# A change to a kernel

A Trainium2 kernel in raw Bass. Each change is traced through the code before it is run; then its result is given, and at the end why.

## The inputs

From the reference program:

~~~python
kernel_name = 'mk_xattn_seq_d1_seqx_r2_da25b8'
~~~

The reference program's inputs, by name, type and shape:

~~~text
x: float32 [4, 2048, 512]
ctx_1024: float32 [4, 77, 512]
mask_BxSxS2_bk1: bool [4, 2048, 77]
L0_xattn_wq: float32 [512, 512]
L0_xattn_wk: float32 [512, 512]
L0_xattn_wv: float32 [512, 512]
L0_xattn_wo: float32 [512, 512]
L0_xattn_gamma: float32 [512]
L0_xattn_beta: float32 [512]
~~~

## The kernel

This version passes the check below.

~~~python
import numpy as np
import concourse.bass as bass
from concourse import mybir
from contextlib import ExitStack
P = 128
NB, LQ, D, H, HD, LK = 4, 2048, 512, 16, 32, 77
KT = D // P
T = NB * LQ // P
NBLK = T // 4
TB = LQ // P
GW = 4 * LK
NG = 4
HH = H // 2
U = T // 2
SCALE = float(np.float32(1.0) / np.sqrt(np.float32(HD)))
EPS = 1e-5
MASKED = -3.0e38
XR = 2
NX = 4
YS = 2
def cross_attention_layernorm(nc, x, xT, ctxT, mask, wq, wk, wv, wo, gamma, beta, out):
    f32, f32r, bf16, u8 = mybir.dt.float32, mybir.dt.float32r, mybir.dt.bfloat16, mybir.dt.uint8
    ALU = mybir.AluOpType
    ACT = mybir.ActivationFunctionType
    AX = mybir.AxisListType
    x_v = x.rearrange("(t p) d -> t p d", p=P)
    out_v = out.rearrange("(t p) d -> t p d", p=P)
    def w_v(w):
        return w.rearrange("(k p) n -> p k n", p=P)
    ctx = ExitStack()
    with ctx:
        def sb(name, shape, dt=f32):
            return ctx.enter_context(nc.sbuf_tensor(name, shape, dt))
        def sem(name):
            return ctx.enter_context(nc.semaphore(name))
        wqh = sb("wqh", [P, KT, D], f32r)
        wql = sb("wql", [P, KT, D], f32r)
        woh = sb("woh", [P, KT, D], f32r)
        wol = sb("wol", [P, KT, D], f32r)
        kh = sb("kh", [P, NG, NB, GW], f32r)
        kl = sb("kl", [P, NG, NB, GW], f32r)
        vs = sb("vs", [LK, NB, D])
        msk = sb("msk", [P, 2, TB * LK], u8)
        mb = sb("mb", [P, 2, TB, LK], bf16)
        poison = sb("poison", [P, T])
        pf = sb("pf", [P, 2, TB])
        gam = sb("gam", [P, D])
        bet = sb("bet", [P, D])
        ident = sb("ident", [P, P])
        mhalf = sb("mhalf", [P, 1])
        xraw = sb("xraw", [P, NX, D])
        xh = sb("xh", [P, 2, KT, D], f32r)
        xl = sb("xl", [P, 2, KT, D], f32r)
        pr = sb("pr", [P, 2, H, LK])
        nm = sb("nm", [P, 2, H])
        sm = sb("sm", [P, 2, H])
        rec = sb("rec", [P, 2, H])
        ptr = sb("ptr", [LK, H, 2 * P])
        ah = sb("ah", [P, NG, 2 * P], f32r)
        al = sb("al", [P, NG, 2 * P], f32r)
        xres = sb("xres", [P, XR, D])
        st = sb("st", [P, 2, 6])
        mv = sb("mv", [P, 2, 2])
        rs = sb("rs", [P, 2, 3])
        ql0 = sb("ql0", [P, NG, D], f32r)
        with ExitStack() as start:
            def early(name, shape):
                return start.enter_context(nc.sbuf_tensor(name, shape, f32))
            wk_sb = early("wk_sb", [P, KT, D])
            wraw = early("wraw", [P, KT, D])
            wv_sb = early("wv_sb", [P, KT, D])
            ctx_sb = early("ctx_sb", [P, KT, NB * LK])
        qh0 = sb("qh0", [P, NG, D], f32r)
        qh1 = sb("qh1", [P, NG, D], f32r)
        ql1 = sb("ql1", [P, NG, D], f32r)
        z = sb("z", [P, 2, D])
        y = sb("y", [P, YS, D])
        qh, ql = (qh0, qh1), (ql0, ql1)
        bank = [ctx.enter_context(nc.psum_tensor(f"bank{i}", [P, 512], f32)) for i in range(8)]
        SB, PTB, AVB, MB = bank[0:2], bank[2:4], bank[4:6], bank[6:8]
        d_k = [sem(f"d_k{k}") for k in range(KT)]
        d_wv, d_wq, d_wo = (sem(n) for n in ("d_wv", "d_wq", "d_wo"))
        d_msk, d_gb = [sem(f"d_msk{i}") for i in range(2)], sem("d_gb")
        d_xt = [sem(f"d_xt{i}") for i in range(NX)]
        d_xr = [sem(f"d_xr{i}") for i in range(XR)]
        d_y = [sem(f"d_y{i}") for i in range(YS)]
        p_k, p_v, p_q, p_s, p_tp, p_pv, p_o = (
            sem(n) for n in ("p_k", "p_v", "p_q", "p_s", "p_tp", "p_pv", "p_o"))
        a_w, a_k, a_v, a_xh, a_qh, a_pt, a_exp, a_ah = (
            sem(n) for n in ("a_w", "a_k", "a_v", "a_xh", "a_qh", "a_pt", "a_exp", "a_ah"))
        v_z, v_w, v_k, v_mb, v_pf, v_ps, v_ql, v_st, v_max, v_sum, v_rec, v_norm, v_al, v_res, v_bs, v_bn, v_y = (
            sem(n) for n in ("v_z", "v_w", "v_k", "v_mb", "v_pf", "v_ps", "v_ql", "v_st", "v_max", "v_sum", "v_rec",
                             "v_norm", "v_al", "v_res", "v_bs", "v_bn", "v_y"))
        g_z, g_id, g_xl, g_c, g_ap, g_y = (
            sem(n) for n in ("g_z", "g_id", "g_xl", "g_c", "g_ap", "g_y"))
        def rstd_count(t):
            return 5 * min(t, T - 2) + 3 * max(t - T + 2, 0) + 3
        misc = [("q", i) for i in range(4)]
        for t in range(T + 3):
            misc += [("q", t + 4)] if t + 4 < T else []
            misc += [("o", t - 3)] if t >= 3 else []
        place = {use: n for n, use in enumerate(misc)}
        def misc_bank(use):
            return MB[place[use] % 2]
        def misc_free(pe, use):
            n = place[use] - 2
            if n < 0:
                return
            kind, i = misc[n]
            reader = {"q": v_ql, "o": v_res}[kind]
            pe.wait_ge(reader, i + 1)
        block = ctx.enter_context(nc.Block())
        @block.sync
        def _(sp):
            for k in range(KT):
                sp.dma_start(ctx_sb[:, k, :], ctxT[:, k, :]).then_inc(d_k[k], 16)
                sp.dma_start(wk_sb[:, k, :], w_v(wk)[:, k, :]).then_inc(d_k[k], 16)
            def load_slice(n):
                if n >= NX:
                    sp.wait_ge(g_xl, n - NX + 1)
                sp.dma_start(xraw[:, n % NX, :], xT[n // KT, :, n % KT, :]).then_inc(d_xt[n % NX], 16)
            def load_res(t):
                if t >= XR:
                    sp.wait_ge(v_res, t - XR + 1)
                sp.dma_start(xres[:, t % XR], x_v[t]).then_inc(d_xr[t % XR], 16)
            for n in range(4):
                load_slice(n)
            sp.dma_start(wraw[:], w_v(wq)).then_inc(d_wq, 16)
            sp.dma_start(wv_sb[:], w_v(wv)).then_inc(d_wv, 16)
            def load_mask(b):
                if b >= 2:
                    sp.wait_ge(v_ps, b - 1)
                sp.dma_start(msk[:, b % 2], mask[:, b * TB * LK:(b + 1) * TB * LK]).then_inc(d_msk[b % 2], 16)
            load_mask(0)
            for n in range(4, 8):
                load_slice(n)
            sp.wait_ge(v_w, 1)
            sp.dma_start(wraw[:], w_v(wo)).then_inc(d_wo, 16)
            for t in range(XR):
                load_res(t)
            sp.dma_start(gam[:], gamma.partition_broadcast(P)).then_inc(d_gb, 16)
            sp.dma_start(bet[:], beta.partition_broadcast(P)).then_inc(d_gb, 16)
            load_mask(1)
            for n in range(8, 11):
                load_slice(n)
            for t in range(T + 4):
                if t + 11 < 4 * NBLK:
                    load_slice(t + 11)
                if t in (TB, 2 * TB):
                    load_mask(t // TB + 1)
                if t >= 4:
                    o = t - 4
                    if o + XR < T:
                        load_res(o + XR)
                    if o < T - 2:
                        sp.wait_ge(g_y, o + 1)
                    else:
                        sp.wait_ge(v_y, 3 * (o - T + 3))
                    sp.dma_start(out_v[o], y[:, o % YS]).then_inc(d_y[o % YS], 16)
            for i in range(YS):
                sp.wait_ge(d_y[i], 16 * len(range(i, T, YS)))
        @block.tensor
        def _(pe):
            for k in range(KT):
                pe.wait_ge(d_k[k], 32)
                for g in range(NG):
                    mm = nc.tensor.matmul(bank[g][:, 0:NB * LK], wk_sb[:, k, g * P:(g + 1) * P], ctx_sb[:, k, :],
                                          start=(k == 0), stop=(k == KT - 1))
                    if k == KT - 1:
                        mm.then_inc(p_k, 1)
            def project_v(b):
                for k in range(KT):
                    last = nc.tensor.matmul(AVB[b % 2][0:LK, :], ctx_sb[:, k, b * LK:(b + 1) * LK], wv_sb[:, k, :],
                                            start=(k == 0), stop=(k == KT - 1))
                last.then_inc(p_v, 1)
            def project_q(i):
                blk, m = i // 4, i % 4
                misc_free(pe, ("q", i))
                pe.wait_ge(g_xl, 4 * (blk + 1))
                o = misc_bank(("q", i))
                n = 0
                for k in range(KT):
                    for w, s in ((wqh, xh), (wqh, xl), (wql, xh)):
                        last = nc.tensor.matmul(o[:], w[:, k, m * P:(m + 1) * P], s[:, blk % 2, k, :],
                                                start=(n == 0), stop=(n == 3 * KT - 1))
                        n += 1
                last.then_inc(p_q, 1)
            def scores(t, groups):
                blk, r = t // 4, t % 4
                for g in groups:
                    i = NG * t + g
                    pe.wait_ge(v_ql, 4 * blk + g + 1)
                    if i >= 2:
                        pe.wait_ge(v_st, i - 1)
                    o = SB[i % 2][:, 0:GW]
                    for n, (w, s) in enumerate(((qh, kh), (qh, kl), (ql, kh))):
                        last = nc.tensor.matmul(o, w[blk % 2][:, g, r * P:(r + 1) * P], s[:, g, t // TB, :],
                                                start=(n == 0), stop=(n == 2))
                    last.then_inc(p_s, 1)
            def transpose_p(t, half):
                pe.wait_ge(v_norm, 2 * t + half + 1)
                for G in (2 * half, 2 * half + 1):
                    i = 4 * t + G
                    if i >= 2:
                        pe.wait_ge(a_pt, i - 1)
                    for j in range(4):
                        last = nc.tensor.transpose(PTB[i % 2][0:LK, j * P:(j + 1) * P], pr[:, t % 2, 4 * G + j, :],
                                                   ident[:])
                    last.then_inc(p_tp, 1)
            def weigh_v(u):
                b = 2 * u // TB
                for p in range(2):
                    pe.wait_ge(a_pt, 8 * u + 4 + 2 * p + 2)
                    if u >= 1:
                        pe.wait_ge(v_al, 2 * (u - 1) + p + 1)
                    for g in (2 * p, 2 * p + 1):
                        for j in range(4):
                            h = 4 * g + j
                            last = nc.tensor.matmul(
                                AVB[p][HD * j:HD * (j + 1), (g % 2) * 2 * P:(g % 2 + 1) * 2 * P],
                                vs[:, b, h * HD:(h + 1) * HD], ptr[:, h, :], start=True, stop=True)
                    last.then_inc(p_pv, 1)
            def project_o(t):
                u, r = t // 2, t % 2
                misc_free(pe, ("o", t))
                o = misc_bank(("o", t))
                n = 0
                for k in range(KT):
                    if k % 2 == 0:
                        pe.wait_ge(v_al, 2 * u + k // 2 + 1)
                    for w, s in ((ah, woh), (ah, wol), (al, woh)):
                        last = nc.tensor.matmul(o[:], w[:, k, r * P:(r + 1) * P], s[:, k, :],
                                                start=(n == 0), stop=(n == 3 * KT - 1))
                        n += 1
                last.then_inc(p_o, 1)
            pe.wait_ge(a_w, 1)
            pe.wait_ge(v_w, 1)
            for i in range(4):
                project_q(i)
            pe.wait_ge(d_wv, 16)
            for b in range(NB):
                if b >= 2:
                    pe.wait_ge(a_v, b - 1)
                project_v(b)
            pe.wait_ge(v_k, 16)
            pe.wait_ge(g_id, 2)
            for t in range(T + 3):
                if t < T:
                    scores(t, (0, 1))
                if 1 <= t <= T:
                    transpose_p(t - 1, 0)
                if t + 4 < T:
                    project_q(t + 4)
                if t < T:
                    scores(t, (2, 3))
                if 1 <= t <= T:
                    transpose_p(t - 1, 1)
                if t == 3:
                    pe.wait_ge(a_w, 2)
                    pe.wait_ge(v_w, 2)
                if t >= 3:
                    project_o(t - 3)
                if 2 <= t <= T and t % 2 == 0:
                    if t == 2:
                        pe.wait_ge(a_v, NB)
                    weigh_v(t // 2 - 1)
        @block.scalar
        def _(act):
            def keep(dst, src):
                return nc.scalar.activation(dst, src, ACT.Copy)
            def keep_x(n):
                act.wait_ge(d_xt[n % NX], 16 * (n // NX + 1))
                if n // KT >= 2:
                    act.wait_ge(p_q, 4 * (n // KT - 1))
                keep(xh[:, n // KT % 2, n % KT, :], xraw[:, n % NX, :]).then_inc(a_xh, 1)
            for n in range(4):
                keep_x(n)
            act.wait_ge(v_z, 1)
            act.wait_ge(d_wq, 16)
            keep(wqh[:], wraw[:]).then_inc(a_w, 1)
            for g in range(NG):
                act.wait_ge(p_k, g + 1)
                for j in range(4):
                    rows = slice(32 * j, 32 * j + 32)
                    keep(kh[rows, g, :, j * LK:(j + 1) * LK],
                         bank[g][rows, 0:NB * LK].rearrange("p (b k) -> p b k", b=NB)).then_inc(a_k, 1)
            for n in range(4, 8):
                keep_x(n)
            def keep_q(i):
                blk, m = i // 4, i % 4
                act.wait_ge(p_q, i + 1)
                if i == 0:
                    act.wait_ge(p_k, NG)
                if i == 4:
                    act.wait_ge(v_w, 2)
                if blk >= 2:
                    act.wait_ge(p_s, 4 * NG * (blk - 1))
                keep(qh[blk % 2][:, m, :], misc_bank(("q", i))[:]).then_inc(a_qh, 1)
            def keep_pt(t, G):
                i = 4 * t + G
                u = t // 2
                act.wait_ge(p_tp, i + 1)
                if u >= 1:
                    act.wait_ge(p_pv, 2 * (u - 1) + G // 2 + 1)
                keep(ptr[:, 4 * G:4 * G + 4, (t % 2) * P:(t % 2 + 1) * P],
                     PTB[i % 2][0:LK, :].rearrange("p (h q) -> p h q", h=4)).then_inc(a_pt, 1)
            def exps(t, half):
                act.wait_ge(v_max, 2 * t + half + 1)
                for h in range(HH * half, HH * half + HH):
                    s = pr[:, t % 2, h, :]
                    last = nc.scalar.activation(s, s, ACT.Exp, bias=nm[:, t % 2, h:h + 1], scale=1.0)
                last.then_inc(a_exp, 1)
            def keep_a(u, p):
                act.wait_ge(p_pv, 2 * u + p + 1)
                if u >= 1:
                    act.wait_ge(p_o, 2 * u)
                keep(ah[:, 2 * p:2 * p + 2, :], AVB[p][:].rearrange("p (g q) -> p g q", g=2)).then_inc(a_ah, 1)
            for i in range(4):
                keep_q(i)
            for b in range(NB):
                act.wait_ge(p_v, b + 1)
                keep(vs[:, b], AVB[b % 2][0:LK, :]).then_inc(a_v, 1)
            for t in range(T + 3):
                if t >= 3 and t % 2 == 1:
                    keep_a((t - 3) // 2, 0)
                    keep_a((t - 3) // 2, 1)
                if 1 <= t <= T:
                    keep_pt(t - 1, 0)
                    keep_pt(t - 1, 1)
                if t < T:
                    exps(t, 0)
                if t == 0:
                    act.wait_ge(d_wo, 16)
                    keep(woh[:], wraw[:]).then_inc(a_w, 1)
                if t + 4 < T:
                    keep_q(t + 4)
                if t + 8 < 4 * NBLK:
                    keep_x(t + 8)
                if 1 <= t <= T:
                    keep_pt(t - 1, 2)
                    keep_pt(t - 1, 3)
                if t < T:
                    exps(t, 1)
        @block.vector
        def _(dve):
            nc.vector.memset(kh[:].bitcast(f32), 0.0).then_inc(v_z, 1)
            dve.wait_ge(a_w, 1)
            nc.vector.tensor_tensor(wql[:], wraw[:], wqh[:].bitcast(f32), ALU.subtract).then_inc(v_w, 1)
            dve.wait_ge(g_z, 1)
            for g in range(NG):
                for j in range(4):
                    rows = slice(32 * j, 32 * j + 32)
                    dve.wait_ge(a_k, 4 * g + j + 1)
                    nc.vector.tensor_tensor(kl[rows, g, :, j * LK:(j + 1) * LK],
                                            bank[g][rows, 0:NB * LK].rearrange("p (b k) -> p b k", b=NB),
                                            kh[rows, g, :, j * LK:(j + 1) * LK].bitcast(f32),
                                            ALU.subtract).then_inc(v_k, 1)
            def mask_bias(b):
                dve.wait_ge(d_msk[b % 2], 16 * (b // 2 + 1))
                nc.vector.tensor_scalar(mb[:, b % 2].rearrange("p t k -> p (t k)"), msk[:, b % 2],
                                        MASKED, None, ALU.mult).then_inc(v_mb, 1)
            def mask_all(b):
                ts = slice(b * TB, (b + 1) * TB)
                nc.vector.tensor_reduce(pf[:, 0], msk[:, b % 2].rearrange("p (t k) -> p t k", k=LK), AX.X,
                                        ALU.min).then_inc(v_pf, 1)
                dve.wait_ge(v_pf, 2 * b + 1)
                nc.vector.tensor_scalar(pf[:, 1], pf[:, 0], MASKED, 10.0, ALU.mult, ALU.mult).then_inc(v_pf, 1)
                dve.wait_ge(v_pf, 2 * b + 2)
                nc.vector.tensor_tensor(poison[:, ts], pf[:, 1], pf[:, 1], ALU.subtract).then_inc(v_ps, 1)
            def low_q(i):
                blk, m = i // 4, i % 4
                dve.wait_ge(a_qh, i + 1)
                nc.vector.tensor_tensor(ql[blk % 2][:, m, :], misc_bank(("q", i))[:],
                                        qh[blk % 2][:, m, :].bitcast(f32), ALU.subtract).then_inc(v_ql, 1)
            def mask_max(t, half):
                if half == 0:
                    dve.wait_ge(v_mb, t // TB + 1)
                if t >= 2:
                    dve.wait_ge(p_tp, 4 * (t - 2) + 2 * half + 2)
                for g in (2 * half, 2 * half + 1):
                    i = NG * t + g
                    dve.wait_ge(p_s, i + 1)
                    nc.vector.scalar_tensor_tensor(
                        out=pr[:, t % 2, 4 * g:4 * g + 4, :], in0=SB[i % 2][:, 0:GW].rearrange("p (h k) -> p h k", h=4),
                        scalar=SCALE, in1=mb[:, t // TB % 2, t % TB, :].unsqueeze(1).broadcast_to([P, 4, LK]),
                        op0=ALU.mult, op1=ALU.add).then_inc(v_st, 1)
                dve.wait_ge(v_st, NG * t + 2 * half + 2)
                nc.vector.tensor_reduce(nm[:, t % 2, HH * half:HH * half + HH], pr[:, t % 2, HH * half:HH * half + HH, :],
                                        AX.X, ALU.max, negate=True).then_inc(v_max, 1)
            def normalise(t, half):
                hs = slice(HH * half, HH * half + HH)
                n = 2 * t + half + 1
                dve.wait_ge(a_exp, n)
                nc.vector.tensor_reduce(sm[:, t % 2, hs], pr[:, t % 2, hs, :], AX.X, ALU.add).then_inc(v_sum, 1)
                dve.wait_ge(v_sum, n)
                nc.vector.reciprocal(rec[:, t % 2, hs], sm[:, t % 2, hs]).then_inc(v_rec, 1)
                dve.wait_ge(v_rec, n)
                nc.vector.tensor_tensor(pr[:, t % 2, hs, :], pr[:, t % 2, hs, :],
                                        rec[:, t % 2, hs].unsqueeze(2).broadcast_to([P, HH, LK]),
                                        ALU.mult).then_inc(v_norm, 1)
            def low_a(u, p):
                dve.wait_ge(a_ah, 2 * u + p + 1)
                nc.vector.tensor_tensor(al[:, 2 * p:2 * p + 2, :], AVB[p][:].rearrange("p (g q) -> p g q", g=2),
                                        ah[:, 2 * p:2 * p + 2, :].bitcast(f32), ALU.subtract).then_inc(v_al, 1)
            def residual(t):
                dve.wait_ge(p_o, t + 1)
                dve.wait_ge(d_xr[t % XR], 16 * (t // XR + 1))
                if 2 <= t < T:
                    dve.wait_ge(g_ap, min(t - 1, T - 2))
                nc.vector.tensor_tensor(z[:, t % 2], misc_bank(("o", t))[:], xres[:, t % XR, :],
                                        ALU.add).then_inc(v_res, 1)
                dve.wait_ge(v_res, t + 1)
                nc.vector.bn_stats(st[:, t % 2], z[:, t % 2]).then_inc(v_bs, 1)
                dve.wait_ge(v_bs, t + 1)
                nc.vector.bn_aggr(mv[:, t % 2], st[:, t % 2]).then_inc(v_bn, 1)
                if t >= T - 2:
                    w, n = t % YS, 3 * (t - T + 2)
                    dve.wait_ge(g_c, rstd_count(t))
                    dve.wait_ge(d_y[w], 16 * (t // YS))
                    nc.vector.tensor_scalar(y[:, w], z[:, t % 2], rs[:, t % 2, 2:3], rs[:, t % 2, 1:2],
                                            ALU.add, ALU.mult).then_inc(v_y, 1)
                    dve.wait_ge(v_y, n + 1)
                    nc.vector.tensor_tensor(y[:, w], y[:, w], gam[:], ALU.mult).then_inc(v_y, 1)
                    dve.wait_ge(v_y, n + 2)
                    nc.vector.tensor_tensor(y[:, w], y[:, w], bet[:], ALU.add).then_inc(v_y, 1)
            mask_bias(0)
            for i in range(4):
                low_q(i)
            for t in range(T + 4):
                if t < T:
                    mask_max(t, 0)
                if t >= 3 and t % 2 == 1 and (t - 3) // 2 < U:
                    low_a((t - 3) // 2, 0)
                    low_a((t - 3) // 2, 1)
                if 1 <= t <= T:
                    normalise(t - 1, 1)
                if t == 0:
                    dve.wait_ge(a_w, 2)
                    nc.vector.tensor_tensor(wol[:], wraw[:], woh[:].bitcast(f32), ALU.subtract).then_inc(v_w, 1)
                if t >= 4:
                    residual(t - 4)
                if t + 4 < T:
                    low_q(t + 4)
                if t % TB == 8 and t // TB + 1 < NB:
                    mask_bias(t // TB + 1)
                if t < T:
                    mask_max(t, 1)
                if t % TB == 2 and t < T:
                    mask_all(t // TB)
                if t < T:
                    normalise(t, 0)
        @block.gpsimd
        def _(pool):
            nc.gpsimd.memset(kl[:].bitcast(f32), 0.0).then_inc(g_z, 1)
            nc.gpsimd.memset(mhalf[:], -0.5)
            nc.gpsimd.memset(ident[:], 0.0).then_inc(g_id, 1)
            pool.wait_ge(g_id, 1)
            nc.gpsimd.affine_select(out=ident[:], in_=ident[:], compare_op=ALU.not_equal, fill=1.0, base=0,
                                    pattern=[[-1, P]], channel_multiplier=1).then_inc(g_id, 1)
            def low_x(n):
                pool.wait_ge(a_xh, n + 1)
                if n // KT >= 2:
                    pool.wait_ge(p_q, 4 * (n // KT - 1))
                nc.gpsimd.tensor_tensor(xl[:, n // KT % 2, n % KT, :], xraw[:, n % NX, :],
                                        xh[:, n // KT % 2, n % KT, :].bitcast(f32), ALU.subtract).then_inc(g_xl, 1)
            for n in range(8):
                low_x(n)
            pool.wait_ge(d_gb, 32)
            for t in range(T + 4):
                if t + 8 < 4 * NBLK:
                    low_x(t + 8)
                if t < 4:
                    continue
                o = t - 4
                e, w = o % 2, o % YS
                pool.wait_ge(v_ps, o // TB + 1)
                pool.wait_ge(v_bn, o + 1)
                nc.gpsimd.tensor_scalar(rs[:, e, 0:1], mv[:, e, 1:2], EPS, poison[:, o:o + 1], ALU.add,
                                        ALU.add).then_inc(g_c, 1)
                nc.gpsimd.tensor_scalar(rs[:, e, 2:3], mv[:, e, 0:1], -1.0, 1.0, ALU.mult,
                                        ALU.mult).then_inc(g_c, 1)
                pool.wait_ge(g_c, rstd_count(o) - 1)
                nc.gpsimd.tensor_tensor(rs[:, e, 1:2], rs[:, e, 0:1], mhalf[:], ALU.pow).then_inc(g_c, 1)
                if o >= T - 2:
                    continue
                pool.wait_ge(g_c, rstd_count(o))
                if o >= YS:
                    pool.wait_ge(d_y[w], 16 * (o // YS))
                nc.gpsimd.tensor_scalar(y[:, w], z[:, e], rs[:, e, 2:3], rs[:, e, 1:2],
                                        ALU.add, ALU.mult).then_inc(g_ap, 1)
                pool.wait_ge(g_ap, o + 1)
                nc.gpsimd.tensor_tensor(y[:, w], y[:, w], gam[:], ALU.mult).then_inc(g_c, 2)
                pool.wait_ge(g_c, rstd_count(o) + 2)
                nc.gpsimd.tensor_tensor(y[:, w], y[:, w], bet[:], ALU.add).then_inc(g_y, 1)
def kernel(x, ctx_1024, mask_BxSxS2_bk1, L0_xattn_wq, L0_xattn_wk, L0_xattn_wv, L0_xattn_wo,
           L0_xattn_gamma, L0_xattn_beta):
    import concourse.bacc as bacc
    from concourse.bass_utils import run_bass_kernel_spmd
    nc = bacc.Bacc("TRN2", target_bir_lowering=False, num_devices=1, dynamic_dma_scratch_size=1024)
    c = np.ascontiguousarray
    x2 = np.asarray(x).reshape(NB * LQ, D)
    arrays = {
        "x": c(x2),
        "xT": c(x2.reshape(NBLK, 512, KT, P).transpose(0, 3, 2, 1)),
        "ctxT": c(np.asarray(ctx_1024).reshape(NB * LK, KT, P).transpose(2, 1, 0)),
        "mask": c(np.asarray(mask_BxSxS2_bk1).reshape(T, P, LK).transpose(1, 0, 2).reshape(P, T * LK)),
        "wq": c(L0_xattn_wq), "wk": c(L0_xattn_wk), "wv": c(L0_xattn_wv), "wo": c(L0_xattn_wo),
        "gamma": c(L0_xattn_gamma), "beta": c(L0_xattn_beta),
    }
    args = [nc.dram_tensor(n, a.shape, mybir.dt.from_np(a.dtype), kind="ExternalInput").ap() for n, a in arrays.items()]
    out = nc.dram_tensor("out", [NB * LQ, D], mybir.dt.float32, kind="ExternalOutput").ap()
    cross_attention_layernorm(nc, *args, out)
    r = run_bass_kernel_spmd(nc, [arrays], core_ids=[0])
    return r.results[0]["out"].reshape(NB, LQ, D)
~~~

## The check

Each version is built for the chip and then run in the instruction-level simulator with its race detector on. The run must end, and the outputs must be finite and agree with the reference within bounds. A version can fail by a data race, a semaphore race, a deadlock, NaN or inf, wrong values, a read of memory that it has not written, or a refusal by the build. The simulator fills memory that was never written with NaN and refuses most reads of bytes that still belong to an earlier tile. The race detector takes semaphore waits and drains, with what follows from them, as order. Queue order serves between TensorE's matmuls and transposes, except in the row-tile case below; on another engine it does not order a compute instruction's write after an earlier compute instruction's read, whatever the distance. It also counts as data races, when nothing orders them, two engines on one PSUM bank and 32-partition quadrant, reads included; two matmuls from different row tiles of one tiling mode into one bank and quadrant; and two Pool instructions in which different Q7 cores both read or both write the same 16 partitions, the cores being counted from each operand's start partition. A wait on an engine's compute instruction covers its earlier compute instructions. Most reads of SBUF or PSUM bytes last written under another tensor's name are refused, padding included.

## Change 1, to the kernel above

~~~diff
--- before.py
+++ after.py
@@ -88,13 +88,11 @@
             sem(n) for n in ("p_k", "p_v", "p_q", "p_s", "p_tp", "p_pv", "p_o"))
         a_w, a_k, a_v, a_xh, a_qh, a_pt, a_exp, a_ah = (
             sem(n) for n in ("a_w", "a_k", "a_v", "a_xh", "a_qh", "a_pt", "a_exp", "a_ah"))
-        v_z, v_w, v_k, v_mb, v_pf, v_ps, v_ql, v_st, v_max, v_sum, v_rec, v_norm, v_al, v_res, v_bs, v_bn, v_y = (
+        v_z, v_w, v_k, v_mb, v_pf, v_ps, v_ql, v_st, v_max, v_sum, v_rec, v_al, v_res, v_bs, v_bn, v_ap, v_y = (
             sem(n) for n in ("v_z", "v_w", "v_k", "v_mb", "v_pf", "v_ps", "v_ql", "v_st", "v_max", "v_sum", "v_rec",
-                             "v_norm", "v_al", "v_res", "v_bs", "v_bn", "v_y"))
-        g_z, g_id, g_xl, g_c, g_ap, g_y = (
-            sem(n) for n in ("g_z", "g_id", "g_xl", "g_c", "g_ap", "g_y"))
-        def rstd_count(t):
-            return 5 * min(t, T - 2) + 3 * max(t - T + 2, 0) + 3
+                             "v_al", "v_res", "v_bs", "v_bn", "v_ap", "v_y"))
+        g_z, g_id, g_xl, g_norm, g_c, g_ap, g_y = (
+            sem(n) for n in ("g_z", "g_id", "g_xl", "g_norm", "g_c", "g_ap", "g_y"))
         misc = [("q", i) for i in range(4)]
         for t in range(T + 3):
             misc += [("q", t + 4)] if t + 4 < T else []
@@ -143,19 +141,19 @@
             load_mask(1)
             for n in range(8, 11):
                 load_slice(n)
-            for t in range(T + 4):
+            for t in range(T + 5):
                 if t + 11 < 4 * NBLK:
                     load_slice(t + 11)
                 if t in (TB, 2 * TB):
                     load_mask(t // TB + 1)
-                if t >= 4:
-                    o = t - 4
-                    if o + XR < T:
-                        load_res(o + XR)
+                if 4 <= t and t - 4 + XR < T:
+                    load_res(t - 4 + XR)
+                if t >= 5:
+                    o = t - 5
                     if o < T - 2:
                         sp.wait_ge(g_y, o + 1)
                     else:
-                        sp.wait_ge(v_y, 3 * (o - T + 3))
+                        sp.wait_ge(v_y, 2 * (o - T + 3))
                     sp.dma_start(out_v[o], y[:, o % YS]).then_inc(d_y[o % YS], 16)
             for i in range(YS):
                 sp.wait_ge(d_y[i], 16 * len(range(i, T, YS)))
@@ -198,7 +196,7 @@
                                                 start=(n == 0), stop=(n == 2))
                     last.then_inc(p_s, 1)
             def transpose_p(t, half):
-                pe.wait_ge(v_norm, 2 * t + half + 1)
+                pe.wait_ge(g_norm, 2 * t + half + 1)
                 for G in (2 * half, 2 * half + 1):
                     i = 4 * t + G
                     if i >= 2:
@@ -387,17 +385,13 @@
                 dve.wait_ge(v_st, NG * t + 2 * half + 2)
                 nc.vector.tensor_reduce(nm[:, t % 2, HH * half:HH * half + HH], pr[:, t % 2, HH * half:HH * half + HH, :],
                                         AX.X, ALU.max, negate=True).then_inc(v_max, 1)
-            def normalise(t, half):
+            def row_sums(t, half):
                 hs = slice(HH * half, HH * half + HH)
                 n = 2 * t + half + 1
                 dve.wait_ge(a_exp, n)
                 nc.vector.tensor_reduce(sm[:, t % 2, hs], pr[:, t % 2, hs, :], AX.X, ALU.add).then_inc(v_sum, 1)
                 dve.wait_ge(v_sum, n)
                 nc.vector.reciprocal(rec[:, t % 2, hs], sm[:, t % 2, hs]).then_inc(v_rec, 1)
-                dve.wait_ge(v_rec, n)
-                nc.vector.tensor_tensor(pr[:, t % 2, hs, :], pr[:, t % 2, hs, :],
-                                        rec[:, t % 2, hs].unsqueeze(2).broadcast_to([P, HH, LK]),
-                                        ALU.mult).then_inc(v_norm, 1)
             def low_a(u, p):
                 dve.wait_ge(a_ah, 2 * u + p + 1)
                 nc.vector.tensor_tensor(al[:, 2 * p:2 * p + 2, :], AVB[p][:].rearrange("p (g q) -> p g q", g=2),
@@ -405,50 +399,56 @@
             def residual(t):
                 dve.wait_ge(p_o, t + 1)
                 dve.wait_ge(d_xr[t % XR], 16 * (t // XR + 1))
-                if 2 <= t < T:
-                    dve.wait_ge(g_ap, min(t - 1, T - 2))
                 nc.vector.tensor_tensor(z[:, t % 2], misc_bank(("o", t))[:], xres[:, t % XR, :],
                                         ALU.add).then_inc(v_res, 1)
                 dve.wait_ge(v_res, t + 1)
                 nc.vector.bn_stats(st[:, t % 2], z[:, t % 2]).then_inc(v_bs, 1)
                 dve.wait_ge(v_bs, t + 1)
                 nc.vector.bn_aggr(mv[:, t % 2], st[:, t % 2]).then_inc(v_bn, 1)
-                if t >= T - 2:
-                    w, n = t % YS, 3 * (t - T + 2)
-                    dve.wait_ge(g_c, rstd_count(t))
-                    dve.wait_ge(d_y[w], 16 * (t // YS))
-                    nc.vector.tensor_scalar(y[:, w], z[:, t % 2], rs[:, t % 2, 2:3], rs[:, t % 2, 1:2],
-                                            ALU.add, ALU.mult).then_inc(v_y, 1)
-                    dve.wait_ge(v_y, n + 1)
-                    nc.vector.tensor_tensor(y[:, w], y[:, w], gam[:], ALU.mult).then_inc(v_y, 1)
-                    dve.wait_ge(v_y, n + 2)
-                    nc.vector.tensor_tensor(y[:, w], y[:, w], bet[:], ALU.add).then_inc(v_y, 1)
+            def standardise(o):
+                w = o % YS
+                dve.wait_ge(g_c, 3 * o + 3)
+                if o >= YS:
+                    dve.wait_ge(d_y[w], 16 * (o // YS))
+                nc.vector.tensor_scalar(y[:, w], z[:, o % 2], rs[:, o % 2, 2:3], rs[:, o % 2, 1:2],
+                                        ALU.add, ALU.mult).then_inc(v_ap, 1)
+            def gain_and_shift(o):
+                w, n = o % YS, 2 * (o - T + 2)
+                dve.wait_ge(v_ap, o + 1)
+                nc.vector.tensor_tensor(y[:, w], y[:, w], gam[:], ALU.mult).then_inc(v_y, 1)
+                dve.wait_ge(v_y, n + 1)
+                nc.vector.tensor_tensor(y[:, w], y[:, w], bet[:], ALU.add).then_inc(v_y, 1)
             mask_bias(0)
             for i in range(4):
                 low_q(i)
             for t in range(T + 4):
+                if 1 <= t <= T:
+                    row_sums(t - 1, 1)
                 if t < T:
                     mask_max(t, 0)
                 if t >= 3 and t % 2 == 1 and (t - 3) // 2 < U:
                     low_a((t - 3) // 2, 0)
                     low_a((t - 3) // 2, 1)
-                if 1 <= t <= T:
-                    normalise(t - 1, 1)
                 if t == 0:
                     dve.wait_ge(a_w, 2)
                     nc.vector.tensor_tensor(wol[:], wraw[:], woh[:].bitcast(f32), ALU.subtract).then_inc(v_w, 1)
+                if t >= 5:
+                    standardise(t - 5)
                 if t >= 4:
                     residual(t - 4)
+                if t == T + 3:
+                    gain_and_shift(T - 2)
+                if t < T:
+                    row_sums(t, 0)
+                    mask_max(t, 1)
                 if t + 4 < T:
                     low_q(t + 4)
                 if t % TB == 8 and t // TB + 1 < NB:
                     mask_bias(t // TB + 1)
-                if t < T:
-                    mask_max(t, 1)
                 if t % TB == 2 and t < T:
                     mask_all(t // TB)
-                if t < T:
-                    normalise(t, 0)
+            standardise(T - 1)
+            gain_and_shift(T - 1)
         @block.gpsimd
         def _(pool):
             nc.gpsimd.memset(kl[:].bitcast(f32), 0.0).then_inc(g_z, 1)
@@ -463,35 +463,44 @@
                     pool.wait_ge(p_q, 4 * (n // KT - 1))
                 nc.gpsimd.tensor_tensor(xl[:, n // KT % 2, n % KT, :], xraw[:, n % NX, :],
                                         xh[:, n // KT % 2, n % KT, :].bitcast(f32), ALU.subtract).then_inc(g_xl, 1)
-            for n in range(8):
-                low_x(n)
-            pool.wait_ge(d_gb, 32)
-            for t in range(T + 4):
-                if t + 8 < 4 * NBLK:
-                    low_x(t + 8)
-                if t < 4:
-                    continue
-                o = t - 4
-                e, w = o % 2, o % YS
+            def normalise(t, half):
+                hs = slice(HH * half, HH * half + HH)
+                n = 2 * t + half + 1
+                pool.wait_ge(v_rec, n)
+                nc.gpsimd.tensor_tensor(pr[:, t % 2, hs, :], pr[:, t % 2, hs, :],
+                                        rec[:, t % 2, hs].unsqueeze(2).broadcast_to([P, HH, LK]),
+                                        ALU.mult).then_inc(g_norm, 1)
+            def deviation(o):
+                e = o % 2
                 pool.wait_ge(v_ps, o // TB + 1)
                 pool.wait_ge(v_bn, o + 1)
                 nc.gpsimd.tensor_scalar(rs[:, e, 0:1], mv[:, e, 1:2], EPS, poison[:, o:o + 1], ALU.add,
                                         ALU.add).then_inc(g_c, 1)
                 nc.gpsimd.tensor_scalar(rs[:, e, 2:3], mv[:, e, 0:1], -1.0, 1.0, ALU.mult,
                                         ALU.mult).then_inc(g_c, 1)
-                pool.wait_ge(g_c, rstd_count(o) - 1)
+                pool.wait_ge(g_c, 3 * o + 1)
                 nc.gpsimd.tensor_tensor(rs[:, e, 1:2], rs[:, e, 0:1], mhalf[:], ALU.pow).then_inc(g_c, 1)
-                if o >= T - 2:
-                    continue
-                pool.wait_ge(g_c, rstd_count(o))
-                if o >= YS:
-                    pool.wait_ge(d_y[w], 16 * (o // YS))
-                nc.gpsimd.tensor_scalar(y[:, w], z[:, e], rs[:, e, 2:3], rs[:, e, 1:2],
-                                        ALU.add, ALU.mult).then_inc(g_ap, 1)
+            def gain_and_shift(o):
+                w = o % YS
+                pool.wait_ge(v_ap, o + 1)
+                nc.gpsimd.tensor_tensor(y[:, w], y[:, w], gam[:], ALU.mult).then_inc(g_ap, 1)
                 pool.wait_ge(g_ap, o + 1)
-                nc.gpsimd.tensor_tensor(y[:, w], y[:, w], gam[:], ALU.mult).then_inc(g_c, 2)
-                pool.wait_ge(g_c, rstd_count(o) + 2)
                 nc.gpsimd.tensor_tensor(y[:, w], y[:, w], bet[:], ALU.add).then_inc(g_y, 1)
+            for n in range(8):
+                low_x(n)
+            for t in range(T + 4):
+                if 1 <= t <= T:
+                    normalise(t - 1, 1)
+                if t + 8 < 4 * NBLK:
+                    low_x(t + 8)
+                if t >= 4:
+                    deviation(t - 4)
+                if t < T:
+                    normalise(t, 0)
+                if 5 <= t < T + 3:
+                    if t == 5:
+                        pool.wait_ge(d_gb, 32)
+                    gain_and_shift(t - 5)
 def kernel(x, ctx_1024, mask_BxSxS2_bk1, L0_xattn_wq, L0_xattn_wk, L0_xattn_wv, L0_xattn_wo,
            L0_xattn_gamma, L0_xattn_beta):
     import concourse.bacc as bacc
~~~

### Trace

1. Hunks in order.
 - Semaphores: `v_norm` and `rstd_count` go; `v_ap` and `g_norm` come.
 - SP: stores shift one trip (`range(T + 5)`, `o = t - 5`), `load_res` stays at `t >= 4`, and the last two stores wait `2 * (o - T + 3)`.
 - PE: `transpose_p` waits `g_norm`.
 - DVE: `normalise` shrinks to `row_sums` (`sm`, `rec`).
 - DVE: `residual` loses its `g_ap` wait and tail.
 - DVE: `standardise` (`z`, `rs` to `y`, `v_ap`) and `gain_and_shift` (`v_y`) are new, and the loop is reordered.
 - Pool: `normalise` (`pr`, `rec`), `deviation` (`mv`, `rs`, `poison`, `g_c` by 3) and `gain_and_shift` (`y`, `g_ap`, `g_y`); the `d_gb` wait moves to t=5.

2. Semaphore counts. `row_sums` runs (0,0), then (0,1), (1,0), and so on, so `v_rec` reaches n=2t+half+1 exactly. Pool's `normalise` runs in the same order, matching `g_norm` in `transpose_p`. Each `deviation` adds 3, so `3*o+3` is its end and `3*o+1` is the first instruction, which wrote `rs[...,0:1]`, the only fresh operand of the pow. `mhalf` precedes the awaited `g_id` memset. All increments of each of these semaphores come from one engine in program order.

3. `pr`. ACT writes it; DVE waits `a_exp`, sums, then does the reciprocal with `v_rec`. Pool waits `v_rec`, whose wait covers the earlier sum read, and so inherits `a_exp`. PE waits `g_norm` before transposing. The next writer, `mask_max(t, half)`, waits `p_tp >= 4*(t-2)+2*half+2`, which lies behind Pool's in-place write. Closed.

4. Could `rec` be overwritten while Pool still reads it? At t=2, half 0, `row_sums(2,0)` follows `mask_max(2,0)`, which waited `p_tp >= 2`; PE got there after `g_norm >= 1`, the end of `normalise(0,0)`. Half 1 waits `p_tp >= 4`, behind `g_norm >= 2`. The same chain orders the new `sm` write after the old reciprocal read, although DVE no longer waits `v_rec` itself. `nm` is also behind the ACT exps on this path.

5. Is `z` safe without the `g_ap` wait? Its reader is now DVE, and queue order does not order a write after a read.
 - `standardise(r-2)` is in trip r+3; `residual(r)` is in trip r+4.
 - Between them `residual(r-1)` executes `dve.wait_ge(v_res, t + 1)` on an addition issued after that `standardise`, which covers it. For r=2: `standardise(0)` at trip 5, `residual(1)` waits `v_res >= 2` at trip 5, `residual(2)` at trip 6.
 - At the end, `standardise(61)` is in trip 66, with `v_res >= 63` before `residual(63)` in trip 67.
 The `st` reuse is covered the same way.

6. `mv` and `rs`. `bn_aggr(o)` in trip o+4 overwrites what `deviation(o-2)` read; `standardise(o-2)` in trip o+3 waited `g_c >= 3*(o-2)+3`. `deviation(o)` overwrites `rs` read by `standardise(o-2)`; its `v_bn >= o+1` covers that DVE read, and through it Pool's own older pow read. `poison` waits `v_ps >= o//TB+1`, as needed.

7. `y`. `standardise(o)` waits `d_y[w] >= 16*(o//2)`, all earlier stores of the slot. Pool waits `v_ap >= o+1`, multiplies by `gam`, waits `g_ap`, adds `bet` with `g_y`. SP waits `g_y >= o+1`. Pool covers trips 5..66, so o=0..61. DVE takes 62 in trip 67 (`v_ap >= 63`, `v_y` to 2) and 63 after the loop (`v_y` to 4). SP waits 2 and 4, and its last trip 68 stores 63. Every tile is stored once.

8. Does DVE read `gam` and `bet` without a `d_gb` wait? `standardise(62)` waits `g_c >= 189`, produced by Pool in trip 66, after Pool's `d_gb >= 32` in trip 5. Ordered.

9. Overlay of the early tensors: `z` (4096 B) and the first 832 B of `y` lie over `ctx_sb` (4928 B). Their first writes come after `p_o >= 1`, behind all PE reads of `ctx_sb`. `ql1` over `wv_sb` is first written by `low_q(4)`, after `a_qh >= 5`, hence `p_q >= 5`, which follows `project_v`. `qh1` keeps `v_w >= 2`.

10. Deadlock, trip 0. DVE: `mask_max(0,0)`, then `a_w >= 2`, `row_sums(0,0)`, `mask_max(0,1)`, `low_q(4)`. ACT: `exps(0,0)`, `woh`, `keep_q(4)`, needing `v_w >= 2` (DVE gives it before `row_sums`) and `p_q >= 5`. PE reaches `project_q(4)` after `scores(0,(0,1))`. No cycle.

11. Deadlock, middle trip t=20.
 - DVE begins with `row_sums(19,1)`, needing `exps(19,1)`. That follows `keep_pt(18,3)`, PE's `transpose_p(18,1)` in trip 19 and Pool's `normalise(18,1)` at the head of its trip 19: all earlier.
 - `standardise(15)` needs `deviation(15)` of Pool trip 19, behind `low_x(27)`, behind ACT's `keep_x(27)` in trip 19. It also needs store 13, from Pool and SP trip 18.
 - `residual(16)` needs `project_o(16)` of PE trip 19 and `load_res(16)` of SP trip 18, which waits `v_res >= 15`.
 - `row_sums(20,0)` needs `exps(20,0)`, behind `transpose_p(19,0)`, which needs `normalise(19,0)` of Pool trip 19.
 - Pool's `deviation(16)` waits on a residual placed before `row_sums(20,0)`, so `normalise(20,0)` can follow.
 - `low_q(24)` after `mask_max(20,1)` is needed only by PE trip 21; `scores(20,(2,3))` needs `v_st >= 82` at most, given by `mask_max(20,0)`.
 The odd-trip `low_a` comes after `keep_a`, fed by `weigh_v` of the previous PE trip and `p_o` from a PE trip that needs only the previous DVE trip's residual.

12. Deadlock, tail. Trips 64..67 drop `mask_max`; `row_sums(63,1)` in trip 64 feeds `normalise(63,1)`. `residual(63)` in trip 67 feeds `deviation(63)`, Pool's last, raising `g_c` to 192, which `standardise(63)` waits for. Its slot needs `d_y[1] >= 496`, i.e. 31 stores, the last being o=61 in SP trip 66.

13. Legality. Pool's `normalise` takes `pr` and `rec`, both fp32 in SBUF, with a broadcast along the free dimension; no PSUM. All new Pool operands start at partition 0, so each Q7 core keeps to its own 16 partitions. DVE's `standardise` uses the tensor and pointer-scalar form the tail already had. Moving `mask_bias` and `mask_all` later in a trip leaves them trips ahead of their readers (`v_mb >= 2` at t=16, `v_ps >= 1` in Pool trip 4). The PSUM readers and their waits are unchanged. The arithmetic is the same product and sums.

14. Forecast: no fault was found. The riskiest new access is the `z` overwrite after DVE's own read without `g_ap`; the `v_res` wait of the intervening `residual` closes it. Next is `rec`, closed by the `p_tp` wait in `mask_max`. The version should pass.

Verdict before the run: it passes the check (chance of passing: 91 in 100).

### Result

The version passed the check. It also gave the right result on a Trainium2 chip.

## Why change 1 passed

A near version deadlocked:

~~~text
DeadlockException: Deadlock detected!
simulate(): machine quiescent with 10 timeline(s) still parked — deadlock:
  Core 0: DVE waits for an instruction of its own.
  Core 0: DVE is stuck at I-10601 (TensorTensor, kernel.py:418): v_ap (Sem148) is 62 and must be >= 63. DVE I-10606 (TensorScalarPtr, kernel.py:413) would add 1, but comes 3 instructions after this wait, on the same engine; 1 more instruction would add to it.
  Core 0: PL is stuck at I-11699 (TensorScalarPtr, kernel.py:477): v_bn (Sem147) is 63 and must be >= 64. DVE I-10613 (BNStatsAggregate, kernel.py:407) would add 1, but comes 7 instructions after I-10601, where DVE is stuck.
[cut]
~~~

From that version to this one:

~~~diff
--- before.py
+++ after.py
@@ -437,5 +437,5 @@
                 if t >= 4:
                     residual(t - 4)
-                if t == T + 2:
+                if t == T + 3:
                     gain_and_shift(T - 2)
                 if t < T:
~~~

The easiest place to break is the tail. DVE now both raises and awaits `v_ap`, and a wait on a semaphore that only the waiting engine raises can be met only by increments issued before it on that engine.

In trip T + 3 = 67, `standardise(t - 5)` is `standardise(62)` and raises `v_ap` to 63. `residual(63)` follows, then `if t == T + 3:` runs `gain_and_shift(T - 2)`, whose wait is `v_ap >= 63`. `standardise(T - 1)` likewise precedes `gain_and_shift(T - 1)` after the loop, giving 64.

The near version has `if t == T + 2:`. In trip 66 only `standardise(61)` has been issued, so `v_ap` is 62. The message says this: DVE is stuck at I-10601 with 62 against 63, and I-10606, which would add 1, comes 3 instructions later on the same engine. Pool's stall follows: `v_bn` is 63 and must be 64, and I-10613 of `residual(63)` also lies behind DVE's wait.

The rule follows from the code's program order; the message confirms it. Removing the `g_ap` wait is also sound: between `standardise(r - 2)` and `residual(r)`, `residual(r - 1)` waits on `v_res` for an addition issued after that read of `z`. This version passed in the simulator and on the chip.

The trace in hindsight. Step 7 decided it: number 62 in trip 67, `v_ap >= 63`; step 12 supports it.

Step 13: "The PSUM readers and their waits are unchanged" is false. `residual` reads `misc_bank(("o", t))` and loses its `g_ap` wait; `p_o` still orders that read.

Step 11: "needed only by PE trip 21" is false. `project_q(25)` needs `v_ql >= 25` there, but `scores(24, (0, 1))` waits for 25 too. Also in step 11, "needs only the previous DVE trip's residual" is false: that PE trip also waits on `v_st`, `v_ql` and `g_norm`. None of these changes the finding.

Step 14 ranked the `z` overwrite riskiest, while the near run broke at the `v_ap` placement. The pass settles the deadlock and `z` doubts in the simulator.

To carry over. When an engine comes to wait on a semaphore that it raises itself, and the two calls sit in one software-pipelined loop under different trip offsets, compute the trip of each for the last items and check that the increment is issued before the wait.
